# A change to a kernel

A Trainium2 kernel in raw Bass. Each change is traced through the code before it is run; then its result is given, and at the end why.

## The inputs

From the reference program:

~~~python
kernel_name = 'mk_gnn_resnorm_d2_gnn_r16_fe69d6'
_drawn_inputs = setup_inputs
def setup_inputs(seed: int=0):
    np.random.seed(seed)
    _w = jnp.asarray
    def _rec_inputs():
        import jax
        import jax.numpy as jnp
        _gk = jax.random.key(seed)
        x = -0.0004402 + 1 * jax.random.normal(jax.random.fold_in(_gk, 1), (6250, 16), jnp.float32)
        src = jax.random.randint(jax.random.fold_in(_gk, 2), (200000,), 0, 6250, jnp.int32)
        dst = jax.random.randint(jax.random.fold_in(_gk, 3), (200000,), 0, 6250, jnp.int32)
        _o = jnp.argsort(dst, stable=True)
        src = src[_o]
        dst = dst[_o]
        edge_attr_16 = -3.57403e-05 + 0.999761 * jax.random.normal(jax.random.fold_in(_gk, 12), (200000, 16), jnp.float32)
        return (x, src, dst, edge_attr_16)
    x, src, dst, edge_attr_16 = _rec_inputs()
    def _L0_gnn_setup():
        import jax, jax.numpy as jnp
        import numpy as np
        N_NODES = 1875
        N_EDGES = 18750
        IN_FEATS = 16
        OUT_FEATS = 16
        EDGE_DIM = 16
        key = jax.random.key(seed)
        ks = jax.random.split(key, 8)
        feat = jax.random.normal(ks[0], (N_NODES, IN_FEATS), dtype=jnp.float32)
        efeat = jax.random.normal(ks[1], (N_EDGES, EDGE_DIM), dtype=jnp.float32)
        W_msg = jax.random.normal(ks[2], (EDGE_DIM, IN_FEATS * OUT_FEATS), dtype=jnp.float32) * 0.1
        b_msg = jnp.zeros((IN_FEATS * OUT_FEATS,), dtype=jnp.float32)
        W_attn = jax.random.normal(ks[3], (EDGE_DIM, IN_FEATS * OUT_FEATS), dtype=jnp.float32) * 0.1
        b_attn = jnp.zeros((IN_FEATS * OUT_FEATS,), dtype=jnp.float32)
        src = jax.random.randint(ks[4], (N_EDGES,), 0, N_NODES, dtype=jnp.int32)
        dst = jax.random.randint(ks[5], (N_EDGES,), 0, N_NODES, dtype=jnp.int32)
        return {'feat': feat, 'efeat': efeat, 'W_msg': W_msg, 'b_msg': b_msg, 'W_attn': W_attn, 'b_attn': b_attn, 'src': src, 'dst': dst}
    _L0_gnn_all = _L0_gnn_setup()
    _L0_gnn_in = {k: v for k, v in _L0_gnn_all.items() if k in ('W_msg', 'b_msg', 'W_attn', 'b_attn')}
    del _L0_gnn_all
    def _L1_gnn_setup():
        import jax, jax.numpy as jnp
        import numpy as np
        N_NODES = 6250
        N_EDGES = 200000
        D_FEAT = 16
        key = jax.random.key(seed)
        k1, k2, k3 = jax.random.split(key, 3)
        x = jax.random.normal(k1, (N_NODES, D_FEAT), dtype=jnp.float32)
        edge_index = jax.random.randint(k2, (2, N_EDGES), 0, N_NODES, dtype=jnp.int64)
        edge_attr = jax.random.normal(k3, (N_EDGES, D_FEAT), dtype=jnp.float32)
        return {'x': x, 'edge_index': edge_index, 'edge_attr': edge_attr}
    _L1_gnn_all = _L1_gnn_setup()
    _L1_gnn_in = {k: v for k, v in _L1_gnn_all.items() if k in ()}
    del _L1_gnn_all
    return {'x': x, 'src': src, 'dst': dst, 'edge_attr_16': edge_attr_16, 'L0_gnn_W_msg': _L0_gnn_in['W_msg'], 'L0_gnn_b_msg': _L0_gnn_in['b_msg'], 'L0_gnn_W_attn': _L0_gnn_in['W_attn'], 'L0_gnn_b_attn': _L0_gnn_in['b_attn']}
def setup_inputs(seed=0):
    import zlib
    import numpy as np
    out = dict(_drawn_inputs(seed))
    spreads = {'L0_gnn_b_msg': (0.0, 0.1), 'L0_gnn_b_attn': (0.0, 0.1)}
    factors = {}
    for name, (base, spread) in spreads.items():
        noise = np.random.default_rng([zlib.crc32(name.encode()), seed]).standard_normal(out[name].shape)
        drawn = base * np.exp(spread * noise) if base else spread * noise
        out[name] = jnp.asarray(drawn.astype(out[name].dtype))
    for name, factor in factors.items():
        out[name] = (out[name] * factor).astype(out[name].dtype)
    return out
~~~

## The kernel

This version passes the check below. Parts that the changes do not touch are left out, as marked.

~~~python
import concourse.bass as bass
from concourse import mybir
from contextlib import ExitStack
N = 6250
E = 200000
L = 8
NC = 49
NP = 128 * NC
EB = 512
NB = 391
EC = 1563
EP = 128 * EC
NT = 239
RC = 240
NR = 128 * RC
RW = 41
DW = 528
# ... lines 18 to 21 left out
def gnn_kernel(nc, xt, dst, src, ea, wc, cst, out):
    f32, bf16, i32 = mybir.dt.float32, mybir.dt.bfloat16, mybir.dt.int32
    ALU, ACT, AX = mybir.AluOpType, mybir.ActivationFunctionType, mybir.AxisListType
    RECD = nc.dram_tensor("rec_d", [EP, RW], i32, kind="Internal").ap()
    RTD = nc.dram_tensor("rt_d", [NR, 4], f32, kind="Internal").ap()
# ... lines 27 to 30 left out
    DTD = nc.dram_tensor("dt_d", [NP, DW], f32, kind="Internal").ap()
    ctx = ExitStack()
    with ctx:
        def sb(name, shape, dt=f32):
            return ctx.enter_context(nc.sbuf_tensor(name, shape, dt))
        def sem(name):
            return ctx.enter_context(nc.semaphore(name))
        CS = sb("CS", [128, 692])
        IDN, TRI, E127 = CS[:, 0:128], CS[:, 128:256], CS[:, 256:257]
        NVAL, RID, IO8 = CS[:, 257:307], CS[:, 307:547], CS[:, 547:555]
# ... lines 41 to 44 left out
        FB = sb("FB", [128, NB])
        JK = sb("JK", [128, 512])
        BC = sb("BC", [128, 50])
# ... lines 48 to 55 stand in the diff
        T1 = sb("T1", [128, NC])
        TI = sb("TI", [128, NC], i32)
        TJ = sb("TJ", [128, NC], i32)
        NRW = sb("NRW", [128, NC])
# ... lines 60 to 64 left out
        M1 = EM[:, 2, 0:960]
# ... lines 66 to 82 left out
        NID = sb("NID", [128, RC])
# ... lines 84 to 87 left out
        VAL = sb("VAL", [128, RC, L])
        INI = sb("INI", [128, RC, L], i32)
        FLG = sb("FLG", [128, RC, L], bf16)
        DI = sb("DI", [128, DW])
        WF = sb("WF", [17, 512])
        WH = sb("WH", [17, 3, 512], bf16)
# ... lines 94 to 105 stand in the diff
        XP = sb("XP", [128, 2, L, K], bf16)
        LT = sb("LT", [K, 2, L * 128], bf16)
        MX = sb("MX", [128, 256])
        MF = sb("MF", [128, 256])
# ... lines 110 to 128 stand in the diff
        Y = sb("Y", [128, NC, 16])
        Y2 = sb("Y2", [128, NC, 16])
        ST = sb("ST", [128, 4, NC])
        RCN2 = sb("RCN2", [128, NC])
        PW = ctx.enter_context(nc.psum_tensor("PW", [128, 4, 512], f32))
        PTB = ctx.enter_context(nc.psum_tensor("PTB", [128, L * 128], bf16))
        PMB = ctx.enter_context(nc.psum_tensor("PMB", [128, 512], f32))
# ... lines 136 to 155 stand in the diff
        def _(sp):
            sp.dma_start(CS[:, :], cst).then_inc(S["d_cs"], 16)
            sp.dma_start(FI[:, :], dst.rearrange("(b e) -> e b", e=EB)[0:1, :],
                         allow_slow_non_contiguous=True).then_inc(S["d_f"], 16)
            sp.dma_start(WF[:, :], wc).then_inc(S["d_w"], 16)
            sp.dma_start(SR[:, :], src.rearrange("(p c) -> p c", c=EC)).then_inc(S["d_sr"], 16)
            eav = ea.rearrange("(p c) k -> p c k", c=EC)
# ... lines 163 to 193 stand in the diff
            sp.dma_start(E0D.rearrange("(p c) -> p c", c=RC), RE[:, :]).then_inc(S["d_s1"], 16)
            sp.dma_start(CND.rearrange("(p c) -> p c", c=RC), RCN[:, :]).then_inc(S["d_s1"], 16)
            sp.dma_start(NIDD[1:NR + 1].rearrange("(p c) -> p c", c=RC), RN[:, :]).then_inc(S["d_s1"], 16)
            sp.dma_start(NIDD[0:1].unsqueeze(0), SENT[:, 0:1]).then_inc(S["d_s1"], 16)
            sp.dma_start(NIDD[NR + 1:NR + 2].unsqueeze(0), SENT[:, 1:2]).then_inc(S["d_s1"], 16)
# ... lines 199 to 205 left out
            sp.wait_ge(S["v_tr"], 6)
            sp.dma_start(MKD.rearrange("(h t) r -> t h r", h=2), MKT[:, :, :]).then_inc(S["d_mkd"], 16)
            sp.wait_ge(S["d_mkd"], 16)
            sp.dma_start(XN[:, :, :], xt[0:NP, :].rearrange("(p c) k -> p c k", c=NC)).then_inc(S["d_xn"], 16)
# ... lines 210 to 225 stand in the diff
            sp.wait_ge(S["d_out"], 32)
        @block.gpsimd
        def _(g):
            g.memset(FLW[:, :], 0.0).then_inc(S["g_m"], 1)
            g.wait_ge(S["g_m"], 1)
            flv = FLW[:, :].rearrange("p (i a o) -> p i a o", a=2, o=16)
# ... lines 232 to 239 stand in the diff
            g.memset(CX[:, 0:1], -1.0).then_inc(S["g_m"], 1)
# ... lines 241 to 265 stand in the diff
                                     bounds_check=N - 1, oob_is_err=False).then_inc(d_st[t % 4], 16)
            rows(0)
            for t in range(NT):
# ... lines 269 to 275 stand in the diff
                rec = REC[:, b, :].rearrange("p (j w) -> p j w", w=RW)
                if t >= 3:
                    g.wait_ge(d_h[b], 128 * (t // 3))
                g.tensor_tensor(IX[:, b, :].unsqueeze(2), rec[:, :, 40:41], INI[:, t, :].unsqueeze(2), ALU.add)\
                    .then_inc(S["g_idx"], 1)
                g.wait_ge(S["g_idx"], t + 1)
                if t >= 3:
                    g.wait_ge(S["v_mult"], 4 * (t - 3) + 4)
# ... lines 284 to 300 stand in the diff
                sums(t)
            for b in range(4):
                g.wait_ge(d_st[b], 16 * len(range(b, NT, 4)))
        @block.scalar
        def _(a):
            a.wait_ge(S["d_w"], 16)
# ... lines 307 to 335 stand in the diff
                    a.wait_ge(S["p_T"], t - 1)
                rec = REC[:, t % 3, :].rearrange("p (j w) -> p j w", w=RW)
                x = XP[:, t % 2, :, :]
                a.activation(x[:, :, 0:48], rec[:, :, 16:40].bitcast(bf16), ACT.Copy).then_inc(S["a_xp"], 1)
                a.activation(x[:, :, 48:80], rec[:, :, 16:32].bitcast(bf16), ACT.Copy).then_inc(S["a_xp"], 1)
                a.activation(x[:, :, 80:96], rec[:, :, 16:24].bitcast(bf16), ACT.Copy).then_inc(S["a_xp"], 1)
                a.activation(x[:, :, 99:100], FLG[:, t, :].unsqueeze(2), ACT.Copy).then_inc(S["a_xp"], 1)
            def evac(t):
                a.wait_ge(S["p_T"], t + 1)
# ... lines 345 to 382 stand in the diff
        @block.tensor
        def _(pe):
            pe.wait_ge(S["d_cs"], 16)
            pe.wait_ge(S["v_p"], 1)
            pe.matmul(PMB[:, 0:NB], ONE, FF[:, :], start=True, stop=True).then_inc(S["p_f"], 1)
            pe.wait_ge(S["v_p"], 3)
            pe.matmul(PMB[:, 0:1], TRI, INC[:, NC - 1:NC], start=True, stop=True).then_inc(S["p_o"], 1)
            pe.wait_ge(S["v_p"], 4)
            pe.transpose(PMB[0:4, 0:128], F4[:, :, RC - 1], IDN).then_inc(S["p_x"], 1)
            pe.wait_ge(S["v_p"], 5)
            pe.transpose(PMB[:, 0:4], CX[:, 0:128], CS[0:4, 0:4]).then_inc(S["p_y"], 1)
            pe.wait_ge(S["v_tr"], 6)
            for h in range(2):
                for k, a in enumerate((TN[:, :, 1:129], TE, TC, TS)):
                    b = (PMB, PDN)[h]
                    pe.transpose(b[:, 128 * k:128 * k + 120], a[:, h, :], CS[0:120, 0:120]).then_inc(S["p_t"], 1)
            pe.wait_ge(S["d_w2"], 160)
            pe.wait_ge(S["v_id"], 1)
            def T(t):
                pe.wait_ge(S["a_xp"], 4 * t + 4)
                if t >= 1:
                    pe.wait_ge(S["a_T"], t)
                for j in range(L):
                    i = pe.transpose(PTB[0:K, 128 * j:128 * j + 128], XP[:, t % 2, j, :], IDB[:, :])
                i.then_inc(S["p_T"], 1)
            def W(t, k):
                if k == 0:
                    pe.wait_ge(S["a_T"], t + 1)
                m = 4 * t + k
                if m >= 2:
                    pe.wait_ge(S["v_mult"], m - 1)
                for j in (2 * k, 2 * k + 1):
                    i = pe.matmul(PW[:, j % 4, :], LT[:, t % 2, 128 * j:128 * j + 128], WS[:, :], start=True, stop=True)
                i.then_inc(S["p_W"], 1)
            def gsum(t, *slots):
                for j in slots:
                    if j == 0:
                        pe.wait_ge(S["v_gm"], 2 * t + 1)
                        if t >= 1:
                            pe.wait_ge(S["a_dn"], t)
# ... lines 423 to 435 stand in the diff
            W(0, 1)
            for t in range(NT + 1):
# ... lines 438 to 448 left out
                if t + 1 < NT:
                    T(t + 1)
                if t < NT:
# ... lines 452 to 463 stand in the diff
                if t < NT:
                    pe.wait_ge(S["v_scan"], 4 * t + 4)
                    pe.transpose(PMB[:, 256:384], MT[:, t % 2, 0:128], IDN)
# ... lines 467 to 483 stand in the diff
        def _(v):
            chain = [0]
            lk = ctx.enter_context(nc.semaphore("v_link"))
            def link(i):
                chain[0] += 1
                i.then_inc(lk, 1)
                v.wait_ge(lk, chain[0])
            v.wait_ge(S["d_cs"], 16)
            v.tensor_copy(IDB[:, :], IDN).then_inc(S["v_id"], 1)
            v.wait_ge(S["d_f"], 16)
            v.tensor_copy(FF[:, :], FI[:, :]).then_inc(S["v_p"], 1)
            v.wait_ge(S["a_w"], 1)
# ... lines 496 to 509 stand in the diff
                for c in range(10 * g5, 10 * g5 + 10):
                    link(v.tensor_scalar(JK[:, 0:NB], FB[:, :], NVAL[:, c:c + 1], None, ALU.is_lt, ALU.add,
                                         accum_out=BC[:, c:c + 1]))
# ... lines 513 to 532 stand in the diff
            link(v.tensor_copy(TI[:, :], T1[:, :]))
            link(v.tensor_scalar(TJ[:, :], TI[:, :], 3, None, ALU.logical_shift_right))
            link(v.tensor_copy(NRW[:, :], TJ[:, :]))
            v.wait_ge(S["g_m"], 8)
            i = v.tensor_tensor_scan(INC[:, :], NRW[:, :], ZR[:, 0:NC], 0.0, ALU.add, ALU.add)
            i.then_inc(S["v_p"], 2)
            v.wait_ge(S["v_p"], 3)
            link(v.tensor_tensor(T1[:, :], INC[:, :], NRW[:, :], ALU.subtract))
            v.wait_ge(S["p_o"], 1)
            link(v.tensor_copy(OFF[:, :], PMB[:, 0:1]))
            link(v.tensor_scalar(NV[:, :, 3], T1[:, :], OFF[:, 0:1], None, ALU.add))
            link(v.tensor_copy(NV[:, :, 0], NVAL[:, 0:NC]))
            link(v.tensor_copy(NV[:, :, 1], SS[:, 0:49]))
# ... lines 546 to 551 stand in the diff
                link(i)
            v.tensor_copy(CY[:, :], F4[:, :, RC - 1]).then_inc(S["v_p"], 1)
            v.wait_ge(S["p_x"], 1)
            link(v.tensor_copy(CT[:, :], PMB[0:4, 0:128]))
            v.tensor_tensor_scan(CX[:, 1:129], CT[:, :], CT[:, :], -1.0, ALU.max, ALU.max).then_inc(S["v_p"], 1)
            v.wait_ge(S["p_y"], 1)
# ... lines 558 to 563 left out
            v.tensor_scalar(RCN[:, :], R1[:, :], float(L), 0.0, ALU.min, ALU.max).then_inc(S["v_rr"], 1)
            v.wait_ge(S["v_rr"], 1)
            link(v.scalar_tensor_tensor(R1[:, :], R3[:, :], -1.0, R2[:, :], ALU.mult, ALU.mult))
            v.tensor_tensor(RE[:, :], R2[:, :], R1[:, :], ALU.add).then_inc(S["v_rr"], 1)
            v.scalar_tensor_tensor(RN[:, :], R3[:, :], float(N), F5[:, 0, :], ALU.mult, ALU.max).then_inc(S["v_rr"], 1)
            v.wait_ge(S["d_tl"], 64)
            mk = MKT[:, :, :].rearrange("t h (k r) -> t h k r", k=3)
            v.tensor_copy(mk[:, :, 0, :], TN[:, :, 1:129]).then_inc(S["v_tr"], 1)
            v.tensor_tensor(mk[:, :, 1, :], TN[:, :, 1:129], TN[:, :, 0:128], ALU.not_equal).then_inc(S["v_tr"], 1)
            v.tensor_tensor(mk[:, :, 2, :], TN[:, :, 1:129], TN[:, :, 2:130], ALU.not_equal).then_inc(S["v_tr"], 1)
            v.wait_ge(S["v_tr"], 3)
            link(v.tensor_scalar(TS[:, :, :], mk[:, :, 2, :], -NONE, NONE, ALU.mult, ALU.add))
            v.wait_ge(S["v_tr"], 3)
            v.tensor_scalar(mk[:, :, 1, :], mk[:, :, 1, :], BIG, None, ALU.mult).then_inc(S["v_tr"], 1)
            v.tensor_scalar(mk[:, :, 2, :], mk[:, :, 2, :], BIG, None, ALU.mult).then_inc(S["v_tr"], 1)
            v.tensor_tensor(TS[:, :, :], TS[:, :, :], TN[:, :, 1:129], ALU.add).then_inc(S["v_tr"], 1)
            for h in range(2):
                v.wait_ge(S["p_t"], 4 * h + 4)
                b = (PMB, PDN)[h]
                for k, a in enumerate((NID, E0, CNT, SX)):
                    v.tensor_copy(a[:, 120 * h:120 * h + 120], b[:, 128 * k:128 * k + 120]).then_inc(S["v_tr"], 1)
            v.wait_ge(S["v_tr"], 14)
            link(v.tensor_tensor(INV[:, :, :], IO8.unsqueeze(1).broadcast_to([128, RC, L]),
                                 CNT[:, :].unsqueeze(2).broadcast_to([128, RC, L]), ALU.is_ge))
            v.tensor_scalar(VAL[:, :, :], INV[:, :, :], -1.0, 1.0, ALU.mult, ALU.add).then_inc(S["v_rb"], 1)
            v.tensor_scalar(INI[:, :, :], INV[:, :, :], float(N), None, ALU.mult).then_inc(S["v_rb"], 1)
            v.tensor_copy(FLG[:, :, :], INV[:, :, :]).then_inc(S["v_rb"], 1)
            for t in range(NT + 1):
                b, e = t % 3, t % 2
                if t < NT:
# ... lines 594 to 602 stand in the diff
                        w = PW[:, 2 * (k % 2):2 * (k % 2) + 2, :].rearrange("p j (i c) -> p (j i) c", c=32)
                        hb = H[:, b, 32 * k:32 * k + 32].unsqueeze(2).broadcast_to([128, 32, 32])
                        v.tensor_tensor(EM[:, b, 1024 * k:1024 * k + 1024].rearrange("p (x c) -> p x c", c=32), w, hb,
                                        ALU.mult).then_inc(S["v_mult"], 1)
                    v.wait_ge(S["v_mult"], 4 * t + 4)
                    if t >= 1:
                        v.wait_ge(S["p_mT"], t)
                    em = EM[:, b, :].rearrange("p (j i a o) -> p i a o j", j=L, a=2, o=16)
                    v.tensor_reduce(MX[:, :].rearrange("p (i o) -> p i o", o=16), em[:, :, 0, :, :], AX.X, ALU.max)\
                        .then_inc(S["v_rmax"], 1)
                def gm(u, h):
                    v.wait_ge(S["a_exp"], 2 * u + h + 1)
                    x = EM[:, u % 3, 2048 * h:2048 * h + 2048].rearrange("p (x a o) -> p x a o", a=2, o=16)
                    v.tensor_tensor(x[:, :, 1, :], x[:, :, 1, :], x[:, :, 0, :], ALU.mult).then_inc(S["v_gm"], 1)
                if t >= 1:
                    gm(t - 1, 0)
                if t < NT:
                    v.wait_ge(S["p_mT"], t + 1)
                    for h in range(2):
                        s = slice(128 * h, 128 * h + 128)
                        init = BIG if t == 0 else MT[:, 1 - e, 128 * h + 127:128 * h + 128]
                        v.tensor_tensor_scan(MF[:, s], MK[:, b, 128:256], PMB[:, s], init, ALU.add, ALU.max)\
                            .then_inc(S["v_scan"], 1)
                    for h in range(2):
                        s = slice(128 * h, 128 * h + 128)
                        v.wait_ge(S["v_scan"], 4 * t + h + 1)
                        v.tensor_tensor_scan(MT[:, e, s][:, ::-1], MK[:, b, 256:384][:, ::-1], MF[:, s][:, ::-1], BIG,
                                             ALU.add, ALU.max).then_inc(S["v_scan"], 1)
                    v.wait_ge(S["v_scan"], 4 * t + 4)
                    if t >= 1:
                        if t >= 2:
                            v.wait_ge(S["a_rel"], t - 1)
                        m0 = MT[:, 1 - e, :].rearrange("p (h r) -> p h r", r=128)[:, :, 127]
                        m1 = MT[:, e, :].rearrange("p (h r) -> p h r", r=128)[:, :, 0]
                        v.tensor_tensor(DL[:, :], m0, m1, ALU.subtract).then_inc(S["v_del"], 1)
                    v.wait_ge(S["p_S"], t + 1)
                    if t >= 4:
                        v.wait_ge(d_st[t % 4], 16 * (t // 4))
# ... lines 641 to 674 stand in the diff
            def layernorm(k):
                link(v.tensor_reduce(ST[:, 0, :], Y[:, :, :], AX.X, ALU.add))
                link(v.tensor_scalar(ST[:, 3, :], ST[:, 0, :], 1.0 / 16, None, ALU.mult))
                link(v.tensor_tensor(XN[:, :, :], Y[:, :, :], bc(ST[:, 3, :]), ALU.subtract))
                link(v.tensor_tensor(Y2[:, :, :], XN[:, :, :], XN[:, :, :], ALU.mult))
                link(v.tensor_reduce(ST[:, 0, :], Y2[:, :, :], AX.X, ALU.add))
                v.tensor_scalar(ST[:, 1, :], ST[:, 0, :], 1.0 / 16, 1.0e-5, ALU.mult, ALU.add).then_inc(S["v_var"], 1)
# ... lines 682 to 688 stand in the diff
            link(v.tensor_tensor(SA[:, :, :], SA[:, :, :], bc(RCN2[:, :]), ALU.mult))
            link(v.tensor_tensor(Y[:, :, :], SA[:, :, :], Y2[:, :, :], ALU.add))
            layernorm(1).then_inc(S["v_fin"], 1)
# ... lines 692 to 724 left out
~~~

## The check

Each version is built for the chip and then run in the instruction-level simulator with its race detector on. The run must end, and the outputs must be finite and agree with the reference within bounds. A version can fail by a data race, a semaphore race, a deadlock, NaN or inf, wrong values, a read of memory that it has not written, or a refusal by the build. The simulator fills memory that was never written with NaN and refuses most reads of bytes that still belong to an earlier tile. The race detector takes semaphore waits and drains, with what follows from them, as order. Queue order serves between TensorE's matmuls and transposes, except in the row-tile case below; on another engine it does not order a compute instruction's write after an earlier compute instruction's read, whatever the distance. It also counts as data races, when nothing orders them, two engines on one PSUM bank and 32-partition quadrant, reads included; two matmuls from different row tiles of one tiling mode into one bank and quadrant; and two Pool instructions in which different Q7 cores both read or both write the same 16 partitions, the cores being counted from each operand's start partition. A wait on an engine's compute instruction covers its earlier compute instructions. Most reads of SBUF or PSUM bytes last written under another tensor's name are refused, padding included.

## Change 1, to the kernel above

~~~diff
--- before.py
+++ after.py
@@ -48,8 +48,7 @@
         QF = sb("QF", [128, 50])
         QI = sb("QI", [128, 50], i32)
         EM = sb("EM", [128, 3, L * 512])
-        BL = EM[:, 1, 0:4 * EB].bitcast(i32).rearrange("p (b e) -> p b e", b=4)
-        BF = EM[:, 1, 4 * EB:8 * EB].rearrange("p (b e) -> p b e", b=4)
+        BF = EM[:, 1, :].rearrange("p (b e) -> p b e", b=8)
         CB = sb("CB", [128, 50])
         SS = sb("SS", [128, 50])
         DG = sb("DG", [128, NC])
@@ -94,12 +93,12 @@
         WD = sb("WD", [17, 512])
         FLW = sb("FLW", [1, 512], bf16)
         WS = sb("WS", [K, 512], bf16)
-        CH = 66
+        CH = 48
         chunks = [(o, min(CH, EC - o)) for o in range(0, EC, CH)]
-        XI = EM[:, 0, 0:2 * CH * 16].rearrange("p (b c k) -> p b c k", b=2, k=16)
+        XI = EM[:, 0, 0:3 * CH * 16].rearrange("p (b c k) -> p b c k", b=3, k=16)
         SR = sb("SR", [128, EC], i32)
-        XD = EM[:, 0, 2 * CH * 16:3 * CH * 16].rearrange("p (c k) -> p c k", k=16)
-        RB = sb("RB", [128, 2, CH, RW], i32)
+        XD = EM[:, 0, 3 * CH * 16:5 * CH * 16].rearrange("p (b c k) -> p b c k", b=2, k=16)
+        RB = sb("RB", [128, 3, CH, RW], i32)
         REC = sb("REC", [128, 3, L * RW], i32)
         IX = sb("IX", [128, 3, L], i32)
         H = sb("H", [128, 3, L * 16])
@@ -110,19 +109,22 @@
         MT = sb("MT", [128, 2, 256])
         MK = sb("MK", [128, 3, 384])
         U = sb("U", [128, 3, 128])
-        SEL = sb("SEL", [128, 3, 128])
+        CM = sb("CM", [128, 3, 128])
+        UA = sb("UA", [128, 2, 128])
         DL = sb("DL", [128, 2])
         DR = sb("DR", [128, 2])
-        AL = sb("AL", [128, 2])
+        AL = sb("AL", [128, 2, 2])
+        CC = sb("CC", [128, 4])
+        DGM = sb("DGM", [128, 4, 128])
+        SE = sb("SE", [128, 2, 16])
         DNS = sb("DNS", [128, 4, DW])
-        DSC = sb("DSC", [128, 512])
-        EV = sb("EV", [128, L, 16])
-        EA = sb("EA", [128, 4, 16])
-        EB2 = sb("EB2", [128, 2, 16])
-        ES = sb("ES", [128, 2, 16])
-        DTT = EM[:, 0, 0:4 * DW].rearrange("p (b w) -> p b w", w=DW)
-        RCP = sb("RCP", [128, 256])
-        PRD = sb("PRD", [128, 256])
+        EV = sb("EV", [128, 2, L, 16])
+        GC = 7
+        NG = NC // GC
+        DTT = EM[:, 0:2, 0:GC * DW].rearrange("p b (c w) -> p b c w", w=DW)
+        LN = EM[:, 2, 0:256 * GC]
+        RR = EM[:, 2, 256 * GC:512 * GC]
+        TP = sb("TP", [128, 256 * GC])
         FT = sb("FT", [128, NC, 16])
         SA = sb("SA", [128, NC, 16])
         XN = sb("XN", [128, NC, 16])
@@ -136,20 +138,20 @@
         PDN = ctx.enter_context(nc.psum_tensor("PDN", [128, 512], f32))
         PAL = ctx.enter_context(nc.psum_tensor("PAL", [128, 512], f32))
         names = """d_cs d_f d_w d_w2 d_sr d_i0 d_i1 d_sc0 d_rl d_s1 d_tl d_mkd d_out d_xn
-            v_id v_p v_pc v_q v_blk v_rr v_tr v_rb v_w v_x1 v_x3
-            v_mult v_rmax v_u v_scan v_del v_sev v_gm v_cm v_sub v_e v_var v_fin
-            p_f p_o p_x p_y p_t p_T p_W p_mT p_S p_MB p_al p_sum
-            a_w a_blk a_x0 a_x2 a_xp a_T a_exp a_rel a_al a_dn a_z a_sa
+            v_id v_p v_pc v_q v_blk v_rr v_tr v_rb v_w v_x1 v_x3 v_nr
+            v_mult v_rmax v_scan v_del v_sev v_gm v_sub v_e v_var v_fin
+            p_f p_o p_x p_y p_t p_T p_W p_mT p_S p_MB p_X p_sum
+            a_w a_hi a_mid a_fs a_xp a_T a_exp a_rel a_al a_dn a_z a_sa a_u a_c a_se a_r
             g_m g_idx g_ev""".split()
         S = {n: sem(n) for n in names}
-        d_xi = [sem(f"d_xi{i}") for i in range(2)]
-        d_ro = [sem(f"d_ro{i}") for i in range(2)]
-        d_bl = [sem(f"d_bl{i}") for i in range(4)]
+        d_xi = [sem(f"d_xi{i}") for i in range(3)]
+        d_ro = [sem(f"d_ro{i}") for i in range(3)]
+        d_bl = [sem(f"d_bl{i}") for i in range(8)]
         d_rec = [sem(f"d_rec{i}") for i in range(3)]
         d_h = [sem(f"d_h{i}") for i in range(3)]
         d_mk = [sem(f"d_mk{i}") for i in range(3)]
         d_st = [sem(f"d_st{i}") for i in range(4)]
-        d_dt = [sem(f"d_dt{i}") for i in range(4)]
+        d_dt = [sem(f"d_dt{i}") for i in range(2)]
         nq = len(chunks)
         block = ctx.enter_context(nc.Block())
         @block.sync
@@ -163,31 +165,31 @@
             recv = RECD.rearrange("(p c) w -> p c w", c=EC)
             def load(q):
                 o, n = chunks[q]
-                if q >= 2:
-                    sp.wait_ge(S["a_x0"], 4 * (q - 2) + 4)
-                    sp.wait_ge(S["v_x1"], q - 1)
-                sp.dma_start(XI[:, q % 2, 0:n, :], eav[:, o:o + n, :]).then_inc(d_xi[q % 2], 16)
-            load(0)
-            load(1)
+                if q >= 3:
+                    sp.wait_ge(S["a_hi"], q - 2)
+                    sp.wait_ge(S["a_fs"], 2 * (q - 3) + 2)
+                    sp.wait_ge(S["v_x1"], q - 2)
+                sp.dma_start(XI[:, q % 3, 0:n, :], eav[:, o:o + n, :]).then_inc(d_xi[q % 3], 16)
+            for q in range(3):
+                load(q)
+            sp.wait_ge(S["a_w"], 2)
+            sp.wait_ge(S["v_w"], 2)
+            sp.wait_ge(S["g_m"], 8)
+            for k, part in enumerate((0, 0, 0, 1, 1, 2)):
+                sp.dma_start(WS[16 * k:16 * k + 16, :], WH[0:16, part, :]).then_inc(S["d_w2"], 16)
+            for k in range(3):
+                sp.dma_start(WS[96 + k:97 + k, :], WH[16:17, k, :]).then_inc(S["d_w2"], 16)
+            sp.dma_start(WS[99:100, :], FLW[:, :]).then_inc(S["d_w2"], 16)
+            sp.dma_start(RTD.rearrange("(p c) w -> p (c w)", c=RC), M1[:, :]).then_inc(S["d_i0"], 16)
             for q, (o, n) in enumerate(chunks):
-                sp.wait_ge(S["a_x0"], 4 * q + 4)
+                sp.wait_ge(S["a_mid"], q + 1)
+                sp.wait_ge(S["a_fs"], 2 * q + 2)
                 sp.wait_ge(S["v_x3"], q + 1)
-                sp.dma_start(recv[:, o:o + n, :], RB[:, q % 2, 0:n, :]).then_inc(d_ro[q % 2], 16)
-                if q == 0:
-                    sp.wait_ge(S["a_w"], 2)
-                    sp.wait_ge(S["v_w"], 2)
-                    sp.wait_ge(S["g_m"], 5)
-                    for k, part in enumerate((0, 0, 0, 1, 1, 2)):
-                        sp.dma_start(WS[16 * k:16 * k + 16, :], WH[0:16, part, :]).then_inc(S["d_w2"], 16)
-                    for k in range(3):
-                        sp.dma_start(WS[96 + k:97 + k, :], WH[16:17, k, :]).then_inc(S["d_w2"], 16)
-                    sp.dma_start(WS[99:100, :], FLW[:, :]).then_inc(S["d_w2"], 16)
-                    sp.wait_ge(S["g_m"], 8)
-                    sp.dma_start(RTD.rearrange("(p c) w -> p (c w)", c=RC), M1[:, :]).then_inc(S["d_i0"], 16)
-                    for c in range(NC):
-                        sp.dma_start(DTD[128 * c:128 * c + 128, :], DI[:, :]).then_inc(S["d_i1"], 16)
-                if q + 2 < nq:
-                    load(q + 2)
+                sp.dma_start(recv[:, o:o + n, :], RB[:, q % 3, 0:n, :]).then_inc(d_ro[q % 3], 16)
+                if q + 3 < nq:
+                    load(q + 3)
+            sp.dma_start(DTD.rearrange("(c p) w -> p c w", p=128), DI[:, :].unsqueeze(1).broadcast_to([128, NC, DW]))\
+              .then_inc(S["d_i1"], 16)
             sp.wait_ge(S["d_sc0"], 16 * NC)
             sp.dma_start(RT[:, :, :], RTD.rearrange("(p c) w -> p c w", c=RC)).then_inc(S["d_rl"], 16)
             sp.wait_ge(S["v_rr"], 3)
@@ -210,16 +212,16 @@
             for t in range(NT):
                 if t >= 3:
                     sp.wait_ge(S["v_scan"], 4 * (t - 3) + 4)
-                    sp.wait_ge(S["v_u"], 2 * (t - 3) + 2)
+                    sp.wait_ge(S["a_u"], 4 * (t - 2) + 2)
                 sp.dma_start(MK[:, t % 3, :], MKD[t:t + 1, :].broadcast_to([128, 384])).then_inc(d_mk[t % 3], 16)
             for b in range(4):
                 sp.wait_ge(d_st[b], 16 * len(range(b, NT, 4)))
             dtv = DTD.rearrange("(p c) w -> p c w", c=NC)
-            for c in range(NC):
-                if c >= 4:
-                    sp.wait_ge(S["v_e"], 3 * (c - 4) + 2)
-                    sp.wait_ge(S["a_sa"], c - 3)
-                sp.dma_start(DTT[:, c % 4, :], dtv[:, c, :]).then_inc(d_dt[c % 4], 16)
+            for g in range(NG):
+                if g >= 2:
+                    sp.wait_ge(S["v_e"], 4 * (g - 2) + 3)
+                    sp.wait_ge(S["a_sa"], g - 1)
+                sp.dma_start(DTT[:, g % 2, :, :], dtv[:, GC * g:GC * g + GC, :]).then_inc(d_dt[g % 2], 16)
             sp.wait_ge(S["v_fin"], 1)
             sp.dma_start(out[0:127 * NC, :].rearrange("(p c) k -> p c k", c=NC), Y2[0:127, :, :]).then_inc(S["d_out"], 16)
             sp.dma_start(out[127 * NC:N, :].unsqueeze(0), Y2[127:128, 0:N - 127 * NC, :]).then_inc(S["d_out"], 16)
@@ -232,8 +234,7 @@
             g.memset(M1[:, :], -1.0).then_inc(S["g_m"], 1)
             g.memset(DI[:, :], 0.0).then_inc(S["g_m"], 1)
             g.wait_ge(S["g_m"], 3)
-            div = DI[:, 0:512].rearrange("p (i a o) -> p i a o", a=2, o=16)
-            g.memset(div[:, :, 0, :], 1.0).then_inc(S["g_m"], 1)
+            g.memset(DI[:, 0:256], 1.0).then_inc(S["g_m"], 1)
             g.memset(flv[:, :, 0, :], PADS).then_inc(S["g_m"], 1)
             g.memset(ZR[:, :], 0.0).then_inc(S["g_m"], 1)
             g.memset(XP[:, :, :, 96:99], 1.0).then_inc(S["g_m"], 1)
@@ -241,25 +242,26 @@
             dv = dst.rearrange("(b e) -> b e", e=EB)
             for c in range(50):
                 g.wait_ge(S["v_q"], c // 10 + 1)
-                if c >= 4:
-                    g.wait_ge(S["a_blk"], c - 3)
-                g.indirect_dma_start(BL[:, c % 4, :], None, dv,
-                                     bass.IndirectOffsetOnAxis(ap=QI[:, c:c + 1], axis=0)).then_inc(d_bl[c % 4], 16)
+                if c >= 8:
+                    g.wait_ge(S["v_blk"], c - 7)
+                g.indirect_dma_start(BF[:, c % 8, :], None, dv,
+                                     bass.IndirectOffsetOnAxis(ap=QI[:, c:c + 1], axis=0)).then_inc(d_bl[c % 8], 16)
             g.wait_ge(S["v_pc"], 1)
             g.wait_ge(S["d_i0"], 16)
             for c in range(NC):
                 g.indirect_dma_start(RTD, bass.IndirectOffsetOnAxis(ap=SI[:, c:c + 1], axis=0), NV[:, c, :], None,
                                      bounds_check=NR - 1, oob_is_err=False).then_inc(S["d_sc0"], 16)
             g.wait_ge(S["v_rb"], 3)
-            for b in range(2):
-                g.wait_ge(d_ro[b], 16 * len(range(b, nq, 2)))
-            g.wait_ge(S["d_i1"], 16 * NC)
+            for b in range(3):
+                g.wait_ge(d_ro[b], 16 * len(range(b, nq, 3)))
             def rows(t):
                 if t >= 3:
                     g.wait_ge(S["a_xp"], 4 * (t - 3) + 4)
                 g.indirect_dma_start(REC[:, t % 3, :], None, RECD,
                                      bass.IndirectOffsetOnAxis(ap=E0[:, t:t + 1], axis=0)).then_inc(d_rec[t % 3], 16)
             def sums(t):
+                if t == 0:
+                    g.wait_ge(S["d_i1"], 16)
                 g.wait_ge(S["a_dn"], t + 1)
                 g.wait_ge(S["v_sev"], t + 1)
                 g.indirect_dma_start(DTD, bass.IndirectOffsetOnAxis(ap=SX[:, t:t + 1], axis=0), DNS[:, t % 4, :], None,
@@ -269,7 +271,7 @@
                 b = t % 3
                 if t >= 2:
                     g.wait_ge(S["g_idx"], t - 1)
-                    g.wait_ge(S["g_ev"], 4 * (t - 2) + 4)
+                    g.wait_ge(S["g_ev"], t - 1)
                 if t + 1 < NT:
                     rows(t + 1)
                 g.wait_ge(d_rec[b], 16 * (t // 3 + 1))
@@ -284,17 +286,10 @@
                 for j in range(L):
                     g.indirect_dma_start(H[:, b, 16 * j:16 * j + 16], None, xt,
                                          bass.IndirectOffsetOnAxis(ap=IX[:, b, j:j + 1], axis=0)).then_inc(d_h[b], 16)
-                n = 4 * t
                 if t >= 2:
                     g.wait_ge(S["p_S"], t - 1)
-                g.tensor_tensor(EV[:, :, :], rec[:, :, 0:16].bitcast(f32), VAL[:, t, :].unsqueeze(2).broadcast_to([128, L, 16]),
-                                ALU.mult).then_inc(S["g_ev"], 1)
-                g.wait_ge(S["g_ev"], n + 1)
-                g.tensor_tensor(EA[:, :, :], EV[:, 0:4, :], EV[:, 4:8, :], ALU.add).then_inc(S["g_ev"], 1)
-                g.wait_ge(S["g_ev"], n + 2)
-                g.tensor_tensor(EB2[:, :, :], EA[:, 0:2, :], EA[:, 2:4, :], ALU.add).then_inc(S["g_ev"], 1)
-                g.wait_ge(S["g_ev"], n + 3)
-                g.tensor_tensor(ES[:, t % 2, :], EB2[:, 0, :], EB2[:, 1, :], ALU.add).then_inc(S["g_ev"], 1)
+                g.tensor_tensor(EV[:, t % 2, :, :], rec[:, :, 0:16].bitcast(f32),
+                                VAL[:, t, :].unsqueeze(2).broadcast_to([128, L, 16]), ALU.mult).then_inc(S["g_ev"], 1)
                 if t >= 3:
                     sums(t - 3)
             for t in range(NT - 3, NT):
@@ -307,29 +302,22 @@
             a.activation(WH[:, 0, :], WF[:, :], ACT.Copy).then_inc(S["a_w"], 1)
             a.wait_ge(S["v_w"], 1)
             a.activation(WH[:, 1, :], WD[:, :], ACT.Copy).then_inc(S["a_w"], 1)
-            def blk(c):
-                a.wait_ge(d_bl[c % 4], 16 * (c // 4 + 1))
-                if c >= 4:
-                    a.wait_ge(S["v_blk"], c - 3)
-                a.activation(BF[:, c % 4, :], BL[:, c % 4, :], ACT.Copy).then_inc(S["a_blk"], 1)
             a.wait_ge(S["d_sr"], 16)
-            c = 0
+            def mid(q):
+                n = chunks[q][1]
+                a.wait_ge(S["v_x1"], q + 1)
+                a.activation(RB[:, q % 3, 0:n, 24:32].bitcast(bf16), XD[:, q % 2, 0:n, :], ACT.Copy).then_inc(S["a_mid"], 1)
             for q, (o, n) in enumerate(chunks):
-                b = q % 2
-                a.wait_ge(d_xi[b], 16 * (q // 2 + 1))
-                if q >= 2:
-                    a.wait_ge(d_ro[b], 16 * (q // 2))
-                a.activation(RB[:, b, 0:n, 16:24].bitcast(bf16), XI[:, b, 0:n, :], ACT.Copy).then_inc(S["a_x0"], 1)
-                a.activation(RB[:, b, 0:n, 0:16].bitcast(f32), XI[:, b, 0:n, :], ACT.Copy).then_inc(S["a_x0"], 1)
-                a.copy(RB[:, b, 0:n, 40:41], SR[:, o:o + n].unsqueeze(2)).then_inc(S["a_x0"], 1)
-                a.wait_ge(S["v_x1"], q + 1)
-                a.activation(RB[:, b, 0:n, 24:32].bitcast(bf16), XD[:, 0:n, :], ACT.Copy).then_inc(S["a_x0"], 1)
-                for _ in range(3):
-                    if c < 50:
-                        blk(c)
-                        c += 1
-            for c in range(c, 50):
-                blk(c)
+                b = q % 3
+                a.wait_ge(d_xi[b], 16 * (q // 3 + 1))
+                if q >= 3:
+                    a.wait_ge(d_ro[b], 16 * (q // 3))
+                a.activation(RB[:, b, 0:n, 16:24].bitcast(bf16), XI[:, b, 0:n, :], ACT.Copy).then_inc(S["a_hi"], 1)
+                if q >= 1:
+                    mid(q - 1)
+                a.activation(RB[:, b, 0:n, 0:16].bitcast(f32), XI[:, b, 0:n, :], ACT.Copy).then_inc(S["a_fs"], 1)
+                a.copy(RB[:, b, 0:n, 40:41], SR[:, o:o + n].unsqueeze(2)).then_inc(S["a_fs"], 1)
+            mid(nq - 1)
             def expand(t):
                 a.wait_ge(d_rec[t % 3], 16 * (t // 3 + 1))
                 if t >= 2:
@@ -345,38 +333,75 @@
                 if t >= 2:
                     a.wait_ge(S["p_W"], 4 * (t - 2) + 4)
                 a.activation(LT[:, t % 2, :], PTB[0:K, :], ACT.Copy).then_inc(S["a_T"], 1)
+            def same(t):
+                a.wait_ge(d_mk[t % 3], 16 * (t // 3 + 1))
+                nid = MK[:, t % 3, 0:128]
+                n = 4 * t - 2 if t else 0
+                pairs = [(U, NID[:, t:t + 1])] + ([(CM, MK[:, (t - 1) % 3, 127:128])] if t else [])
+                for k, (_, ref) in enumerate(pairs):
+                    a.activation(UA[:, k, :], nid, ACT.Abs, bias=ref, scale=-1.0).then_inc(S["a_u"], 1)
+                a.wait_ge(S["a_u"], n + len(pairs))
+                for k, (to, _) in enumerate(pairs):
+                    a.activation(to[:, t % 3, :], UA[:, k, :], ACT.Relu, bias=1.0, scale=-1.0).then_inc(S["a_u"], 1)
+                a.wait_ge(S["a_u"], 4 * t + 2)
+            def carried(t):
+                a.wait_ge(S["p_X"], t)
+                a.wait_ge(S["a_al"], t)
+                for h in range(2):
+                    a.activation(CC[:, h:4:2], PAL[:, h:4:2], ACT.Copy, scale=AL[:, t % 2, h:h + 1])\
+                     .then_inc(S["a_c"], 1)
+                a.wait_ge(S["a_c"], 6 * (t - 1) + 2)
+                for q in range(4):
+                    a.activation(DGM[:, q, :], IDN, ACT.Copy, scale=CC[:, q:q + 1]).then_inc(S["a_c"], 1)
             a.wait_ge(S["v_rb"], 3)
             a.wait_ge(S["g_m"], 8)
             expand(0)
             evac(0)
             expand(1)
+            same(0)
             for t in range(NT + 1):
                 if t + 1 < NT:
                     evac(t + 1)
                 if t + 2 < NT:
                     expand(t + 2)
+                if t + 1 < NT:
+                    same(t + 1)
                 if 1 <= t < NT:
                     a.wait_ge(S["v_del"], t)
+                    if t >= 2:
+                        a.wait_ge(S["a_al"], t - 1)
+                        a.wait_ge(S["a_c"], 6 * (t - 2))
                     a.activation(DR[:, :], DL[:, :], ACT.Relu, scale=-1.0).then_inc(S["a_rel"], 1)
                     a.wait_ge(S["a_rel"], t)
-                    if t >= 2:
-                        a.wait_ge(S["p_al"], t - 1)
-                    a.activation(AL[:, :], DR[:, :], ACT.Exp, scale=-1.0).then_inc(S["a_al"], 1)
+                    a.activation(AL[:, t % 2, :], DR[:, :], ACT.Exp, scale=-1.0).then_inc(S["a_al"], 1)
+                if t + 1 < NT:
+                    a.wait_ge(S["v_sev"], t + 1)
+                    a.activation(SE[:, t % 2, :], DNS[:, t % 4, 512:528], ACT.Copy, scale=E127).then_inc(S["a_se"], 1)
                 if t < NT:
                     e = EM[:, t % 3, :].rearrange("p (x a o) -> p x a o", a=2, o=16)
                     a.wait_ge(S["v_sub"], t + 1)
                     for h in range(2):
                         v = e[:, 64 * h:64 * h + 64, 0, :]
                         a.activation(v, v, ACT.Exp).then_inc(S["a_exp"], 1)
+                if t >= 2:
+                    carried(t - 1)
                 if t >= 1:
                     u = t - 1
                     a.wait_ge(S["p_sum"], u + 1)
                     if u >= 4:
                         a.wait_ge(d_st[u % 4], 16 * (u // 4))
                     a.activation(DNS[:, u % 4, 0:512], PDN[:, :], ACT.Copy).then_inc(S["a_dn"], 1)
-            for c in range(NC):
-                a.wait_ge(d_dt[c % 4], 16 * (c // 4 + 1))
-                a.activation(SA[:, c, :], DTT[:, c % 4, 512:528], ACT.Copy).then_inc(S["a_sa"], 1)
+            for g in range(NG):
+                a.wait_ge(d_dt[g % 2], 16 * (g // 2 + 1))
+                d = DTT[:, g % 2, :, 0:512].rearrange("p c (a i o) -> p c a i o", a=2, o=16)
+                if g >= 1:
+                    a.wait_ge(S["a_r"], 2 * g)
+                a.activation(LN.rearrange("p (c i o) -> p c i o", i=16, o=16), d[:, :, 0, :, :], ACT.Ln).then_inc(S["a_r"], 1)
+                a.activation(SA[:, GC * g:GC * g + GC, :], DTT[:, g % 2, :, 512:528], ACT.Copy).then_inc(S["a_sa"], 1)
+                a.wait_ge(S["a_r"], 2 * g + 1)
+                if g >= 1:
+                    a.wait_ge(S["v_e"], 4 * (g - 1) + 3)
+                a.activation(RR, LN, ACT.Exp, scale=-1.0).then_inc(S["a_r"], 1)
             for k in range(2):
                 a.wait_ge(S["v_var"], k + 1)
                 a.activation(ST[:, 2, :], ST[:, 1, :], ACT.Sqrt).then_inc(S["a_z"], 1)
@@ -423,13 +448,22 @@
                     if j == 4:
                         pe.wait_ge(S["v_gm"], 2 * t + 2)
                     last = t == 0 and j == L - 1
-                    i = pe.matmul(PDN[:, :], U[:, t % 3, :], EM[:, t % 3, 512 * j:512 * j + 512], start=(j == 0), stop=last)
+                    em = EM[:, t % 3, 512 * j:512 * j + 512].rearrange("p (i a o) -> p a i o", a=2, o=16)
+                    i = pe.matmul(PDN[:, :], U[:, t % 3, :], em, start=(j == 0), stop=last)
                     if last:
                         i.then_inc(S["p_sum"], 1)
+            def column(t):
+                pe.wait_ge(S["a_dn"], t)
+                pe.wait_ge(S["v_sev"], min(t + 2, NT))
+                for q in range(4):
+                    i = pe.matmul(PAL[:, q:q + 1], DNS[:, (t - 1) % 4, 128 * q:128 * q + 128], E127, start=True, stop=True)
+                i.then_inc(S["p_X"], 1)
             def carry(t):
                 if t >= 1:
-                    pe.wait_ge(S["v_cm"], t)
-                    pe.matmul(PDN[:, :], SEL[:, t % 3, :], DSC[:, :], start=False, stop=True).then_inc(S["p_sum"], 1)
+                    pe.wait_ge(S["a_c"], 6 * t)
+                    for q in range(4):
+                        i = pe.matmul(PDN[:, 128 * q:128 * q + 128], CM[:, t % 3, :], DGM[:, q, :], start=False, stop=(q == 3))
+                    i.then_inc(S["p_sum"], 1)
             pe.wait_ge(S["v_tr"], 14)
             T(0)
             W(0, 0)
@@ -452,12 +486,16 @@
                     pe.wait_ge(S["v_rmax"], t + 1)
                     pe.transpose(PMB[:, 0:128], MX[:, 0:128], IDN)
                     pe.transpose(PMB[:, 128:256], MX[:, 128:256], IDN).then_inc(S["p_mT"], 1)
-                    pe.wait_ge(S["g_ev"], 4 * t + 4)
-                    pe.wait_ge(S["v_u"], 2 * t + 2)
-                    i = pe.matmul(PAL[:, 256:272], U[:, t % 3, :], ES[:, t % 2, :], start=True, stop=(t == 0))
+                    pe.wait_ge(S["g_ev"], t + 1)
+                    pe.wait_ge(S["a_u"], 4 * t + 2)
+                    if t >= 3:
+                        pe.wait_ge(S["a_c"], 6 * (t - 2))
+                    for j in range(L):
+                        i = pe.matmul(PAL[:, 256:272], U[:, t % 3, :], EV[:, t % 2, j, :], start=(j == 0),
+                                      stop=(t == 0 and j == L - 1))
                     if t >= 1:
-                        pe.wait_ge(S["v_sev"], t)
-                        i = pe.matmul(PAL[:, 256:272], SEL[:, t % 3, :], DNS[:, (t - 1) % 4, 512:528], start=False, stop=True)
+                        pe.wait_ge(S["a_se"], t)
+                        i = pe.matmul(PAL[:, 256:272], CM[:, t % 3, :], SE[:, (t - 1) % 2, :], start=False, stop=True)
                     i.then_inc(S["p_S"], 1)
                 if t >= 1:
                     gsum(t - 1, 0)
@@ -467,17 +505,11 @@
                     pe.transpose(PMB[:, 384:512], MT[:, t % 2, 128:256], IDN).then_inc(S["p_MB"], 1)
                 if t >= 1:
                     gsum(t - 1, 1, 2)
-                if 1 <= t < NT:
-                    pe.wait_ge(S["a_al"], t)
-                    pe.wait_ge(S["v_sev"], t + 1)
-                    if t >= 2:
-                        pe.wait_ge(S["v_cm"], t - 1)
-                    for h in range(2):
-                        i = pe.transpose(PAL[:, 128 * h:128 * h + 128], AL[:, h:h + 1].broadcast_to([128, 128]), IDN)
-                    i.then_inc(S["p_al"], 1)
                 if t + 1 < NT:
                     W(t + 1, 0)
                     W(t + 1, 1)
+                if t >= 2:
+                    column(t - 1)
             gsum(NT - 1, 3, 4, 5, 6, 7)
             carry(NT - 1)
         @block.vector
@@ -496,14 +528,26 @@
             v.tensor_tensor(WD[:, :], WF[:, :], WH[:, 0, :], ALU.subtract).then_inc(S["v_w"], 1)
             v.wait_ge(S["a_w"], 2)
             v.tensor_tensor(WH[:, 2, :], WD[:, :], WH[:, 1, :], ALU.subtract).then_inc(S["v_w"], 1)
-            def x_diff(q):
-                o, n = chunks[q]
-                b = q % 2
-                v.wait_ge(S["a_x0"], 4 * q + 1)
-                v.tensor_tensor(XD[:, 0:n, :], XI[:, b, 0:n, :], RB[:, b, 0:n, 16:24].bitcast(bf16), ALU.subtract).then_inc(S["v_x1"], 1)
-                v.wait_ge(S["a_x0"], 4 * q + 4)
-                v.tensor_tensor(RB[:, b, 0:n, 32:40].bitcast(bf16), XD[:, 0:n, :], RB[:, b, 0:n, 24:32].bitcast(bf16), ALU.subtract).then_inc(S["v_x3"], 1)
-                v.wait_ge(S["v_x3"], q + 1)
+            def diff(q):
+                n = chunks[q][1]
+                v.wait_ge(S["a_hi"], q + 1)
+                if q >= 2:
+                    v.wait_ge(S["v_x3"], q - 1)
+                v.tensor_tensor(XD[:, q % 2, 0:n, :], XI[:, q % 3, 0:n, :], RB[:, q % 3, 0:n, 16:24].bitcast(bf16),
+                                ALU.subtract).then_inc(S["v_x1"], 1)
+            def low(q):
+                n = chunks[q][1]
+                v.wait_ge(S["a_mid"], q + 1)
+                v.tensor_tensor(RB[:, q % 3, 0:n, 32:40].bitcast(bf16), XD[:, q % 2, 0:n, :],
+                                RB[:, q % 3, 0:n, 24:32].bitcast(bf16), ALU.subtract).then_inc(S["v_x3"], 1)
+            def parts(n):
+                for _ in range(n):
+                    if done[0] < nq:
+                        diff(done[0])
+                    if 1 <= done[0] <= nq:
+                        low(done[0] - 1)
+                    done[0] += 1
+            done = [0]
             v.wait_ge(S["p_f"], 1)
             link(v.tensor_copy(FB[:, :], PMB[:, 0:NB]))
             for g5 in range(5):
@@ -513,20 +557,14 @@
                 s = slice(10 * g5, 10 * g5 + 10)
                 link(v.tensor_scalar(QF[:, s], BC[:, s], 1.0, 0.0, ALU.subtract, ALU.max))
                 v.tensor_copy(QI[:, s], QF[:, s]).then_inc(S["v_q"], 1)
-            c = 0
-            def blk(c):
-                v.wait_ge(S["a_blk"], c + 1)
-                v.tensor_scalar(JK[:, :], BF[:, c % 4, :], NVAL[:, c:c + 1], None, ALU.is_lt, ALU.add,
+                parts(1)
+            for c in range(50):
+                v.wait_ge(d_bl[c % 8], 16 * (c // 8 + 1))
+                v.tensor_scalar(JK[:, :], BF[:, c % 8, :], NVAL[:, c:c + 1], None, ALU.is_lt, ALU.add,
                                 accum_out=CB[:, c:c + 1]).then_inc(S["v_blk"], 1)
                 v.wait_ge(S["v_blk"], c + 1)
-            for q in range(nq):
-                x_diff(q)
-                for _ in range(3):
-                    if c < 50:
-                        blk(c)
-                        c += 1
-            for c in range(c, 50):
-                blk(c)
+                if c % 4 == 3:
+                    parts(1)
             link(v.scalar_tensor_tensor(SS[:, :], QF[:, :], float(EB), CB[:, :], ALU.mult, ALU.add))
             link(v.tensor_tensor(DG[:, :], SS[:, 1:50], SS[:, 0:49], ALU.subtract))
             link(v.tensor_scalar(T1[:, :], DG[:, :], 7.0, None, ALU.add))
@@ -546,6 +584,7 @@
             link(v.tensor_copy(NV[:, :, 2], SS[:, 1:50]))
             link(v.tensor_scalar(T1[:, :], NRW[:, :], 0.0, NONE, ALU.is_equal, ALU.mult))
             v.tensor_tensor(SI[:, :], T1[:, :], NV[:, :, 3], ALU.add).then_inc(S["v_pc"], 1)
+            parts(nq + 1 - done[0])
             v.wait_ge(S["d_rl"], 16)
             for f in range(4):
                 i = v.tensor_tensor_scan(F4[:, f, :], RT[:, :, f], RT[:, :, f], -1.0, ALU.max, ALU.max)
@@ -594,9 +633,6 @@
                     v.wait_ge(d_mk[b], 16 * (t // 3 + 1))
                     if t >= 3:
                         v.wait_ge(S["p_sum"], t - 2)
-                    v.tensor_scalar(U[:, b, :], MK[:, b, 0:128], NID[:, t:t + 1], None, ALU.is_equal).then_inc(S["v_u"], 1)
-                    v.tensor_scalar(SEL[:, b, :], MK[:, b, 0:128], NID[:, max(t - 1, 0):max(t - 1, 0) + 1], E127,
-                                    ALU.is_equal, ALU.mult).then_inc(S["v_u"], 1)
                     v.wait_ge(d_h[b], 128 * (t // 3 + 1))
                     for k in range(4):
                         v.wait_ge(S["p_W"], 4 * t + k + 1)
@@ -641,34 +677,29 @@
                     v.tensor_copy(DNS[:, t % 4, 512:528], PAL[:, 256:272]).then_inc(S["v_sev"], 1)
                 if t >= 1:
                     gm(t - 1, 1)
-                if t >= 2:
-                    u = t - 1
-                    v.wait_ge(S["a_dn"], u)
-                    v.wait_ge(S["p_al"], u)
-                    if u >= 2:
-                        v.wait_ge(S["p_sum"], u)
-                    dn = DNS[:, (u - 1) % 4, 0:512].rearrange("p (i a o) -> p i a o", a=2, o=16)
-                    al = PAL[:, 0:256].rearrange("p (i o) -> p i o", o=16).unsqueeze(2).broadcast_to([128, 16, 2, 16])
-                    v.tensor_tensor(DSC[:, :].rearrange("p (i a o) -> p i a o", a=2, o=16), dn, al, ALU.mult)\
-                        .then_inc(S["v_cm"], 1)
                 if t < NT:
                     v.wait_ge(S["p_MB"], t + 1)
                     x = EM[:, b, :].rearrange("p (j i a o) -> p j i a o", j=L, a=2, o=16)
                     mb = PMB[:, 256:512].rearrange("p (i o) -> p i o", o=16)
                     v.tensor_tensor(x[:, :, :, 0, :], x[:, :, :, 0, :], mb.unsqueeze(1).broadcast_to([128, L, 16, 16]),
                                     ALU.subtract).then_inc(S["v_sub"], 1)
-            for c in range(NC):
-                v.wait_ge(d_dt[c % 4], 16 * (c // 4 + 1))
-                d = DTT[:, c % 4, 0:512].rearrange("p (i a o) -> p i a o", a=2, o=16)
-                v.reciprocal(RCP[:, :].rearrange("p (i o) -> p i o", o=16), d[:, :, 0, :]).then_inc(S["v_e"], 1)
-                v.wait_ge(S["v_e"], 3 * c + 1)
-                v.tensor_tensor(PRD[:, :].rearrange("p (i o) -> p i o", o=16), d[:, :, 1, :],
-                                RCP[:, :].rearrange("p (i o) -> p i o", o=16), ALU.mult).then_inc(S["v_e"], 1)
-                v.wait_ge(S["v_e"], 3 * c + 2)
-                v.tensor_reduce(FT[:, c, :], PRD[:, :].rearrange("p (i o) -> p o i", o=16), AX.X, ALU.add)\
-                    .then_inc(S["v_e"], 1)
-            v.wait_ge(S["v_e"], 3 * NC)
-            v.wait_ge(S["a_sa"], NC)
+            for g in range(NG):
+                d = DTT[:, g % 2, :, 0:512].rearrange("p c (a i o) -> p c a i o", a=2, o=16)
+                r4, t4 = (x.rearrange("p (c i o) -> p c i o", i=16, o=16) for x in (RR, TP[:, :]))
+                v.wait_ge(d_dt[g % 2], 16 * (g // 2 + 1))
+                v.wait_ge(S["a_r"], 2 * g + 2)
+                if g >= 1:
+                    v.wait_ge(S["v_e"], 4 * g)
+                v.tensor_tensor(t4, d[:, :, 0, :, :], r4, ALU.mult).then_inc(S["v_e"], 1)
+                v.wait_ge(S["v_e"], 4 * g + 1)
+                v.scalar_tensor_tensor(TP[:, :], TP[:, :], 2.0, RR, ALU.subtract, ALU.mult).then_inc(S["v_e"], 1)
+                v.wait_ge(S["v_e"], 4 * g + 2)
+                v.tensor_tensor(t4, d[:, :, 1, :, :], t4, ALU.mult).then_inc(S["v_e"], 1)
+                v.wait_ge(S["v_e"], 4 * g + 3)
+                v.tensor_reduce(FT[:, GC * g:GC * g + GC, :], TP[:, :].rearrange("p (c i o) -> p c o i", i=16, o=16), AX.X,
+                                ALU.add).then_inc(S["v_e"], 1)
+            v.wait_ge(S["v_e"], 4 * NG)
+            v.wait_ge(S["a_sa"], NG)
             v.wait_ge(S["d_xn"], 16)
             def bc(a):
                 return a.unsqueeze(2).broadcast_to([128, NC, 16])
@@ -682,7 +713,7 @@
                 v.wait_ge(S["a_z"], k + 1)
                 link(v.reciprocal(ST[:, 0, :], ST[:, 2, :]))
                 return v.tensor_tensor(Y2[:, :, :], XN[:, :, :], bc(ST[:, 0, :]), ALU.mult)
-            link(v.tensor_tensor(Y[:, :, :], XN[:, :, :], FT[:, :, :], ALU.add))
+            link(v.tensor_tensor(Y[:, :, :], XN[:, :, :], FT[:, :, :], ALU.subtract))
             link(layernorm(0))
             link(v.tensor_scalar(T1[:, :], DG[:, :], 1.0, None, ALU.max))
             link(v.reciprocal(RCN2[:, :], T1[:, :]))
~~~

### Trace

1. Hunks, in order.
- BL goes; BF is all of EM[:,1], eight f32 slots of 512.
- CH becomes 48; XI and RB get three slots, XD two in EM[:,0].
- SEL, DSC, EA, EB2, ES, RCP and PRD go; CM, UA, CC, DGM, SE and TP come; AL and EV get two slots; DTT, LN and RR lie in EM.
- Semaphores are renamed; d_xi and d_ro are 3, d_bl 8, d_dt 2.
- SP: loads, chunk loop, one DTD fill, MK waits, grouped DTT loads.
- Pool: DI memset, gathers into BF, one EV multiply.
- ACT: mid, same, carried, SE, Ln/Exp tail.
- PE: a-major gsum, column, four carry matmuls, eight EV matmuls.
- DVE: diff/low/parts, no U/SEL/DSC work, Newton tail, and a subtract for FT.

2. Sizes. XI ends at 3·48·16 = 2304 and XD at 3840, within 4096. BF uses 8·512 = 4096. DTT uses 7·528 = 3696 per slot; LN and RR end at 3584. Growth per partition: RB +1968, TP +7168, DGM +2048, UA +1024, EV +512, others about 150, minus DSC 2048, RCP and PRD 2048, EA/EB2/ES 512. That is near 8.3 KB. Many allocations are left out, so the total cannot be formed.

3. Gather dtype. `g.indirect_dma_start(BF[:, c % 8, :], None, dv, ...)` now takes int32 into f32. Does the value survive? The Trainium skill's DMA page ties a cast during DMA to the Pool queue, and this is on it. Node numbers below 6250 are exact. Slot reuse: c = 8 waits `v_blk` 1, which is block 0 counted; c = 49 waits 42, block 41, same slot 1. DVE waits `d_bl[c % 8]` 16·(c//8+1), with one gather in flight per semaphore.

4. Chunk pipeline. nq = 33 (32·48 = 1536, then 27). For q = 3, `load(3)` runs after chunk 0's store and waits a_hi 1, a_fs 2, v_x1 1: every XI slot 0 reader. ACT for q = 3 waits d_ro[0] 16 before refilling RB. diff(2) waits v_x3 1, so low(0) has read XD slot 0; low(0) waited a_mid 1, so mid(0) has too. low(q) waits a_mid q+1, whose mid waited v_x1 q+1. parts runs 5 + 12 = 17 times, then 34 − 17 = 17: diff 0..32 and low 0..32 are all issued.

5. Can the start hang? DVE waits in the block loop need only Pool gathers, which need v_q. ACT's q = 3 needs store 0, which needs low(0), issued by the second parts call. SP waits a_w 2, v_w 2 and g_m 8, none of which needs SP beyond its first loads. The final parts call stands before `v.wait_ge(S["d_rl"], 16)`, and SP reaches that load after the last chunk. No circle.

6. EM reuse by the main loop. DVE passes d_rl, which follows all chunk waits, d_sc0 and d_i0. The block reads were each waited through v_blk. That covers XI, XD, BF and M1.

7. DTD fill. One increment of 16 is awaited in `sums(0)` before the first scatter. DI is 1.0 in columns 0:256, 0 elsewhere; g_m still totals eight.

8. U and CM. same(0) makes 2 a_u increments and later ones 4, so a_u is 4t+2 after same(t). For t = 1, n = 2, wait 4, final 6. Relu(1 − |difference|) equals the equality test on integers. MK load 3 waits a_u 6: same(1), the last to read MK slot 0 column 127, and v_scan 4. Slot t%3 of U and CM is rewritten at ACT trip t−1, after trip t−2 waited `p_sum` t−2, which covers tile t−3.

9. Carry algebra. column(x) puts row 127 of DNS, column 128q+m, in PAL[m,q]. In a-major order q = 2a+h, and `PAL[:, h:4:2]` is scaled by AL of half h. DGM is a diagonal of CC, and CM is constant over partitions, so the matmul adds CM(r)·CC[m,q]. Correct. The start is on gsum slot 0 over the whole bank; carry has start=False and accumulates. The em view of 2,16,16 gives 512 columns, in the same order.

10. PAL bank: PE, ACT and DVE all touch it. At PE trip t, the tile t matmuls wait a_c 6(t−2) for t ≥ 3, so ACT's reads for column(t−2) are over. DVE copies after p_S t+1. column(t−1) then waits `min(t + 2, NT)` with argument t−1, that is v_sev t+1, so DVE has read. For t = 5: a_c 18, p_S 6, v_sev 6, column(4), p_X 4. At t = 239, v_sev 239 is reachable. ACT's read waits p_X. column's start clears bits only between finished groups. The collision rule of the PSUM page is met.

11. ACT's own buffers. AL slot t%2 at t waits a_c 6(t−2): carried(t−2) has read it. DR is rewritten after a_al t−1. CC at carried(x) needs the DGM reads of carried(x−1): a_c 6(x−1) is waited at the same trip. On trip NT that wait is skipped; but trip NT−1 waited p_sum NT−1, which carry(NT−2) follows from a_c 6(NT−2). That p_sum order also frees DGM.

12. SE and EV. SE slot t%2 is written after v_sev t+1, which follows p_S t+1, past the reader of tile t−1. Tile T waits a_se T. EV slot t%2 waits p_S t−1, tile t−2 done. rows(t+1) waits g_ev t−1, tile t−2's REC slot.

13. Steady-state circle? ACT trip t needs v_sev t+1, needing p_S t+1, a_se t and a_c 6(t−2), all from ACT trip t−1. carried(t−1) needs p_X t−1 at PE trip t, before ACT waits p_sum t. The place of `carry` in the loop is in left-out lines; a_c 6(t−2) from trip t−1 suffices from PE trip t on. No circle is seen.

14. Tail. DTT loads follow all d_st, hence the last a_dn and p_sum. Load g waits v_e 4(g−2)+3 and a_sa g−1; the Ln reader is covered through a_r. LN is rewritten after a_r 2g, RR after v_e 4(g−1)+3, TP after v_e 4g. Denominators start at 1 or are sums near or above 1, so Ln is finite. (s·r − 2)·r is the negated Newton step, and `XN - FT` restores the sign. At g = 6, v_e reaches 28 = 4·NG.

15. Weighing: no race, circle or value fault was met. The riskiest new access is the PAL bank shared by three engines, closed by `pe.wait_ge(S["a_c"], 6 * (t - 2))` with the v_sev wait in column. What remains is the unseen space total and the builder's handling of the new operands. The forecast is a pass.

Verdict before the run: it passes the check (chance of passing: 77 in 100).

### Result

The version passed the check.

## Why change 1 passed

A near version deadlocked:

~~~text
DeadlockException: Deadlock detected!
simulate(): machine quiescent with 31 timeline(s) still parked — deadlock:
  core 0 I-11834: parked on SemWait { wait: SyncWait { sync_type: semaphore, id: 161, ant_name: Some("a_c"), wait_mode: sem_ge_imm, wait_value: Some(6), wait_reg: None }, receive_overhead_ns: 8 }
  core 0 I-1667: parked on SemWait { wait: SyncWait { sync_type: semaphore, id: 157, ant_name: Some("a_dn"), wait_mode: sem_ge_imm, wait_value: Some(2), wait_reg: None }, receive_overhead_ns: 8 }
[cut]
~~~

From that version to this one:

~~~diff
--- before.py
+++ after.py
@@ -371,5 +371,5 @@
                     if t >= 2:
                         a.wait_ge(S["a_al"], t - 1)
-                        a.wait_ge(S["a_c"], 6 * (t - 1))
+                        a.wait_ge(S["a_c"], 6 * (t - 2))
                     a.activation(DR[:, :], DL[:, :], ACT.Relu, scale=-1.0).then_inc(S["a_rel"], 1)
                     a.wait_ge(S["a_rel"], t)
~~~

ACT's loop orders its own reuse of `AL` and `CC`, and this is where it could most easily have broken. At trip t it writes `AL[:, t % 2, :]`, last read by `carried(t-2)`. It waits `a.wait_ge(S["a_c"], 6 * (t - 2))`, which `carried(t-2)`, issued at trip t−1, has already supplied. At t = 2 the value is 0; at t = 3 it is 6, supplied by `carried(1)` at trip 2.

The near version waits `6 * (t - 1)`. At t = 2 that asks for 6, but the six increments come from `carried(1)`, which stands later in the same trip on the same in-order queue. ACT waits for instructions behind its own wait.

The message fits. I-11834 on `a_c` 6 is likely that ACT wait, though PE's `carry(1)` waits the same value. `a_dn` is 1 after trip 1, so I-1667 on 2 is likely Pool's `sums(1)`, a consequence; PE waits for that value too. The code's queue order decides the case.

`PAL` is kept apart by `pe.wait_ge(S["a_c"], 6 * (t - 2))` and `pe.wait_ge(S["v_sev"], min(t + 2, NT))`.

The trace in hindsight. Step 11 decided it: it pairs `a_c` 6(t−2) with `carried(t-2)`, the exact line that differs. It argues safety of the buffers and does not spell out that the wait is met before the trip; step 13 does, with `a_c` 6(t−2) coming from trip t−1.

Step 5 is false in "need only Pool gathers": `parts(1)` stands inside the block loop and also waits `a_hi`, `a_mid` and `v_x3`. Those are met, so its conclusion holds. The other recounted numbers agree.

Step 13 rested on the left-out place of `carry`, step 2 on an unformed space total. The pass settles both, and the int32-to-f32 gather of step 3, for the checker; the chip was not run.

To carry over. When a change adds a wait on an engine's own semaphore to protect a rotating buffer, count the increments issued on that queue before the wait in the first trip that executes it; asking for the current trip's later increments hangs.
